# A change to a kernel

A Trainium2 kernel in raw Bass. Each change is traced through the code before it is run; then its result is given, and at the end why.

## The inputs

The reference program's inputs, by name, type and shape:

~~~text
L0_attn_x: float32 [1, 4096, 256]
L0_attn_W_kqv: float32 [256, 768]
L0_ffn_gate_weight: float32 [64, 256]
L0_ffn_e_bias: float32 [64]
L0_ffn_w1: float32 [64, 128, 256]
L0_ffn_w2: float32 [64, 256, 128]
L0_ffn_w3: float32 [64, 128, 256]
L0_ffn_shared_gate: float32 [256, 256]
L0_ffn_shared_up: float32 [256, 256]
L0_ffn_shared_down: float32 [256, 256]
L0_c: float32 [1, 256]
L0_wmod: float32 [256, 1536]
L1_attn_w_q: float32 [16, 16, 16]
L1_attn_w_k: float32 [16, 16, 16]
L1_attn_w_v: float32 [16, 16, 16]
L1_ffn_Wq: float32 [256, 512]
L1_ffn_Wk: float32 [256, 512]
L1_ffn_Wv: float32 [256, 512]
L1_ffn_Wqa: float32 [256, 64]
L1_ffn_Wqb: float32 [64, 512]
L1_ffn_Wka: float32 [256, 64]
L1_ffn_Wkb: float32 [64, 512]
L1_ffn_Wg1a: float32 [256, 16]
L1_ffn_Wg1b: float32 [16, 512]
L1_ffn_bg1: float32 [512]
L1_ffn_Wg2a: float32 [256, 16]
L1_ffn_Wg2b: float32 [16, 512]
L1_ffn_bg2: float32 [512]
L1_ffn_We: float32 [256, 4]
L1_ffn_Wga: float32 [256, 64]
L1_ffn_Wgb: float32 [64, 512]
L1_ffn_norm_w: float32 [64]
L1_ffn_Wo: float32 [512, 256]
L1_c: float32 [1, 256]
L1_wmod: float32 [256, 1536]
~~~

## The kernel

This version passes the check below. Parts that the changes do not touch are left out, as marked.

~~~python
from contextlib import ExitStack, contextmanager
import concourse.bass as bass
from concourse import mybir
P = 128
T = 4096
D = 256
KD = D // P
NT = T // P
CH = 512
NC = T // CH
TC = CH // P
LN_EPS = 1e-5
# ... lines 13 to 21 left out
E = 64
F = 128
FS = 256
CAP = 256
TOPK = 8
NGRP, GE, TOPG = 8, 8, 4
ROUTE_SCALE = 2.5
SLOTS = E * CAP
PAY = D + E
TAKEN = -1e30
SPARE = P
# ... lines 33 to 36 left out
    def sem(name):
        taken.append(nc.alloc_semaphore(prefix + name))
        return taken[-1]
# ... lines 40 to 48 left out
        sem = ctx.enter_context(fresh_semaphores(nc, "mod_"))
# ... lines 50 to 163 left out
def chunk_pairs(body, chunks=NC):
# ... lines 165 to 171 left out
def project_heads(nc, xres, mod, ident, x_in, w_in, q_laid, k_laid, v_aug, k_aux, q_aux):
    with ExitStack() as ctx:
        sb = lambda n, s, d=F32: ctx.enter_context(nc.sbuf_tensor("proj_" + n, s, d))
        pb = lambda n, s, d=F32: ctx.enter_context(nc.psum_tensor("proj_" + n, s, d))
        sem = ctx.enter_context(fresh_semaphores(nc, "proj_"))
# ... lines 177 to 196 left out
        with nc.Block() as block:
            @block.sync
            def _(sp):
                x_view = x_in.rearrange("a (n p) d -> p (a n) d", p=P)
                sp.dma_start(w[:, :, :], w_in.rearrange("(k p) n -> p k n", p=P)).then_inc(w_loaded, 16)
                with sp.Fori(0, NC // 2) as t:
# ... lines 203 to 208 left out
                with sp.Fori(0, NC // 2) as t:
# ... lines 210 to 218 left out
                for i in range(2):
                    for b in range(NB):
                        sp.wait_ge(parts_stored[i][b], 16 * NPART * (NC // 2))
                sp.wait_ge(aux_set, 32)
            @block.gpsimd
            def _(pool):
# ... lines 225 to 230 left out
                with pool.Fori(0, NC // 2) as t:
# ... lines 232 to 235 left out
                for i in range(2):
                    pool.wait_ge(v_stored[i], 16 * (NC // 2))
# ... lines 238 to 317 left out
STEPS = NG * NC
# ... lines 319 to 329 left out
    def __init__(self, eng, semaphore, base=0, passed=None, always=False):
        self.eng, self.semaphore, self.base, self.n, self.passed, self.always = eng, semaphore, base, 0, passed, always
# ... lines 332 to 337 left out
class Routing:
    def __init__(self, keep):
# ... lines 340 to 353 left out
        self.best, self.mask, self.maskb = sb("best", [P, TC, TOPK]), sb("mask", [P, TC, E]), sb("maskb", [P, TC, E], BF16)
        self.wsum, self.ranks = sb("wsum", [P, TC]), sb("ranks", [P, 2, TC, E])
        self.key8, self.none8 = sb("key8", [P, TC, TOPK]), sb("none8", [P, TC, TOPK])
        self.now = sb("now", [P, TC, TOPK], I32)
# ... lines 358 to 382 left out
def normalised_rows(eng, link, r, x, mod):
    h = r.pay[:, :, 0:D]
    for j in range(TC):
        last = eng.tensor_scalar(r.pay[:, j, 0:D], x(j), r.aggr[:, j, 0:1], r.rstd[:, j:j + 1], ALU.subtract, ALU.mult)
    link(last)
    link(eng.tensor_tensor(h, h, every_tile(mod[:, CB, :]), ALU.mult))
    return eng.tensor_tensor(h, h, every_tile(mod[:, SB, :]), ALU.add)
def pair_extremes(dve, link, r, high, low, n):
    (h0, l0), (h1, m1, l1) = (high[0], low[0]), (high[1], high[2], low[1])
    dve.tensor_tensor(h1[:, :, :], h0[:, :, 0:n], h0[:, :, n:2 * n], ALU.max)
    dve.tensor_tensor(m1[:, :, :], h0[:, :, 0:n], h0[:, :, n:2 * n], ALU.min)
    link(dve.tensor_tensor(l1[:, :, :], l0[:, :, 0:n], l0[:, :, n:2 * n], ALU.max))
    link(dve.tensor_tensor(l1[:, :, :], l1[:, :, :], m1[:, :, :], ALU.max))
def group_extremes(dve, link, r):
    link(dve.tensor_tensor(r.biased[:, :, :], r.scores[:, :, :], every_tile(r.bias[:, :]), ALU.add))
    v = r.biased[:, :, :].rearrange("p n (g e) -> p (n g) e", g=NGRP)
    dve.tensor_tensor(r.hi[:, :, :], v[:, :, 0:4], v[:, :, 4:8], ALU.max)
    link(dve.tensor_tensor(r.lo[:, :, :], v[:, :, 0:4], v[:, :, 4:8], ALU.min))
    pair_extremes(dve, link, r, (r.hi, r.hi2, r.mid2), (r.lo, r.lo2), 2)
def group_order(dve, link, r):
    pair_extremes(dve, link, r, (r.hi2, r.hi3, r.mid3), (r.lo2, r.lo3), 1)
    link(dve.tensor_tensor(r.gsum[:, :, :].rearrange("p n (g a) -> p (n g) a", a=1), r.hi3[:, :, :], r.lo3[:, :, :],
                           ALU.add))
    other = r.gsum[:, :, :].unsqueeze(2).to_broadcast([P, TC, NGRP, NGRP])
    own = r.gsum[:, :, :].unsqueeze(3).to_broadcast([P, TC, NGRP, NGRP])
    dve.tensor_tensor(r.ahead[:, :, :, :], other, own, ALU.is_gt)
    return dve.tensor_tensor(r.tied[:, :, :, :], other, own, ALU.is_equal)
def open_groups(eng, link, r):
    link(eng.tensor_tensor(r.tied[:, :, :, :], r.tied[:, :, :, :],
                           r.below[:, :, :].unsqueeze(1).to_broadcast([P, TC, NGRP, NGRP]), ALU.mult))
    link(eng.tensor_tensor(r.ahead[:, :, :, :], r.ahead[:, :, :, :], r.tied[:, :, :, :], ALU.add))
    for w in (4, 2):
        link(eng.tensor_tensor(r.ahead[:, :, :, 0:w], r.ahead[:, :, :, 0:w], r.ahead[:, :, :, w:2 * w], ALU.add))
    link(eng.tensor_tensor(r.rank[:, :, :], r.ahead[:, :, :, 0], r.ahead[:, :, :, 1], ALU.add))
    link(eng.tensor_scalar(r.rank[:, :, :], r.rank[:, :, :], float(TOPG), None, ALU.is_lt))
    return eng.tensor_tensor(r.open[:, :, :].rearrange("p n (g e) -> p n g e", g=NGRP),
                             r.biased[:, :, :].rearrange("p n (g e) -> p n g e", g=NGRP),
                             r.rank[:, :, :].unsqueeze(3).to_broadcast([P, TC, NGRP, GE]), ALU.mult)
def best_experts(dve, link, r):
    for n in range(TC):
        last = dve.max(out=r.best[:, n, :], in_=r.open[:, n, :])
    link(last, held=True)
    for n in range(TC):
        last = dve.match_replace(out=r.picked[:, n, :], in_to_replace=r.best[:, n, :], in_values=r.open[:, n, :],
                                 imm_value=TAKEN)
    link(last)
def expert_mask(dve, r):
    dve.tensor_scalar(r.mask[:, :, :], r.picked[:, :, :], TAKEN, None, ALU.is_equal)
    return dve.tensor_scalar(r.maskb[:, :, :], r.picked[:, :, :], TAKEN, None, ALU.is_equal)
def weight_sums(dve, link, r):
    link(dve.tensor_reduce(r.wsum[:, :], r.pay[:, :, D:D + E], AX, ALU.add))
    link(dve.tensor_scalar_add(r.wsum[:, :], r.wsum[:, :], 1e-20))
    return dve.reciprocal(r.wsum[:, :], r.wsum[:, :])
def weights_and_places(eng, link, r, ahead_here, in_tiles):
    weights = r.pay[:, :, D:D + E]
    base, pos, fits = r.biased, r.picked, r.open
    link(eng.tensor_scalar(r.wsum[:, :], r.wsum[:, :], ROUTE_SCALE, None, ALU.mult))
    eng.tensor_tensor(weights, weights, r.wsum[:, :].unsqueeze(2).to_broadcast([P, TC, E]), ALU.mult)
    link(eng.tensor_tensor(base[:, 1, :], in_tiles[:, 0, :], r.taken[:, :], ALU.add))
    eng.tensor_tensor(pos[:, 0, :], ahead_here[:, 0, :], r.taken[:, :], ALU.add)
    for n in range(2, TC):
        link(eng.tensor_tensor(base[:, n, :], in_tiles[:, n - 1, :], base[:, n - 1, :], ALU.add))
    eng.tensor_tensor(r.taken[:, :], in_tiles[:, TC - 1, :], base[:, TC - 1, :], ALU.add)
    link(eng.tensor_tensor(pos[:, 1:TC, :], ahead_here[:, 1:TC, :], base[:, 1:TC, :], ALU.add))
    link(eng.tensor_scalar(fits[:, :, :], pos[:, :, :], float(CAP), None, ALU.is_lt))
    eng.tensor_tensor(fits[:, :, :], fits[:, :, :], r.mask[:, :, :], ALU.mult)
    link(eng.tensor_tensor(pos[:, :, :], pos[:, :, :], every_tile(r.first_row[:, :]), ALU.add))
    return eng.tensor_tensor(pos[:, :, :], pos[:, :, :], fits[:, :, :], ALU.mult)
def chosen_slots(dve, link, r):
    for n in range(TC):
        last = dve.max(out=r.key8[:, n, :], in_=r.picked[:, n, :])
    link(last)
    link(dve.tensor_scalar(r.none8[:, :, :], r.key8[:, :, :], 0.0, None, ALU.is_equal))
    link(dve.scalar_tensor_tensor(out=r.key8[:, :, :], in0=r.none8[:, :, :], scalar=r.spare[:, 0:1],
                                  in1=r.key8[:, :, :], op0=ALU.mult, op1=ALU.add))
    return dve.tensor_scalar_add(r.now[:, :, :], r.key8[:, :, :], -1.0)
def send_rows(pool, r, x_rows, scattered, pace=None):
    for n in range(TC):
        for k in range(TOPK):
            if pace is not None:
                pace(n * TOPK + k)
            pool.indirect_dma_start(out=x_rows, out_offset=bass.IndirectOffsetOnAxis(
                ap=r.now[:, n, k:k + 1].bitcast(U32), axis=0), in_=r.pay[:, n, :], in_offset=None,
                bounds_check=SLOTS - 1, oob_is_err=False).then_inc(scattered[(n * TOPK + k) % 2], 16)
def routing_constants(pool, r, const_set):
    pool.memset(r.below[:, :, :], 0.0).then_inc(const_set, 1)
    pool.memset(r.prior[:, :], 0.0).then_inc(const_set, 1)
    pool.memset(r.onesb[:, :], 1.0).then_inc(const_set, 1)
    pool.memset(r.taken[:, :], 0.0).then_inc(const_set, 1)
    pool.memset(r.power[:, :], -0.5).then_inc(const_set, 1)
    pool.memset(r.eps[:, :], LN_EPS).then_inc(const_set, 1)
    pool.wait_ge(const_set, 6)
    pool.affine_select(out=r.below[:, :, :], in_=r.below[:, :, :], compare_op=ALU.is_ge, fill=1.0, base=0,
                       pattern=[[-1, NGRP], [1, NGRP]], channel_multiplier=0).then_inc(const_set, 1)
    pool.affine_select(out=r.prior[:, :], in_=r.prior[:, :], compare_op=ALU.is_ge, fill=1.0, base=0,
                       pattern=[[-1, P]], channel_multiplier=1).then_inc(const_set, 1)
    pool.iota(r.first_row[:, :], pattern=[[CAP, E]], base=1, channel_multiplier=0,
              allow_small_or_imprecise_dtypes=True).then_inc(const_set, 1)
# ... lines 481 to 488 stand in the diff
INVERT_AT, DIVIDE_AT, STATS_AT, MEANS_AT = (0, 24), ((0, 27), (0, 30), (0, 33), (0, 36)), (
    (0, 43), (0, 46), (0, 49), (0, 52)), (0, 55)
ONE_MORE_AT, SIGMOID_AT = (1, 26), ((1, 29), (1, 34), (1, 39), (1, 44))
BIASED_AT, HALVES_AT, QUARTERS_AT, SECOND_AT, PAIRS_AT, LAST_SECOND_AT, GROUP_SUM_AT, AHEAD_AT, TIED_AT = (
    (1, 49), (1, 52), (1, 55), (1, 57), (1, 59), (1, 61), (1, 63), (2, 1), (2, 4))
BEST_AT, REPLACE_AT, MASK_AT, MASKB_AT = ((2, 11), (2, 13)), ((2, 15), (2, 18)), (2, 20), (2, 22)
WSUM_AT, WSUM_SAFE_AT, WSUM_INVERSE_AT = (2, 26), (2, 28), (2, 29)
KEYS_AT, NONE_AT, SPARE_AT, NOW_AT = ((2, 40), (2, 42)), (2, 44), (2, 45), (2, 46)
def unit_at(k):
    return AHEAD + 2 * k + 1
def extras_ahead(g, u):
    return sum(1 for xg, xk in EXTRA if xg < g or xg == g and unit_at(xk) < u)
def unit_place(c, g, d, u):
    ahead = g + d - 1
    if isinstance(c, int) and NG * c + ahead < 0:
        return u
    block, row = c + ahead // NG, ahead % NG
    place = UNITS * (NG * c + g + d) + u
    if isinstance(block, int) and block == 0:
        return place
    return place + len(EXTRA) * (block - 1) + extras_ahead(row, u)
def extra_place(c, i):
    g, k = EXTRA[i]
    return UNITS * (NG * c + g + 1) + unit_at(k) + 1 + len(EXTRA) * (c - 1) + i
def extra_behind(c, g, d, u, back):
    ahead = g + d - 1
    for i, (xg, xk) in enumerate(EXTRA):
        if c + ahead // NG >= 1 and xg == ahead % NG and unit_at(xk) + back == u:
            return i
    return None
def extra_buffer(i):
    return (unit_at(EXTRA[i][1]) + 1 + i) % 2
DVE_LINKS, POOL_LINKS = 18, 19
SENT = 16 * TC * TOPK
def bias_attention(nc, q_laid, k_laid, m_rows, v_aug, x_rows, y_rows, hT_rows, xres, mod, ident, r, slots, w_router, e_bias):
    with ExitStack() as ctx:
        sb = lambda n, s, d=F32: ctx.enter_context(nc.sbuf_tensor("attn_" + n, s, d))
        pb = lambda n, s, d=F32: ctx.enter_context(nc.psum_tensor("attn_" + n, s, d))
        sem = ctx.enter_context(fresh_semaphores(nc, "attn_"))
        keys = [sb(f"keys{i}", [P, NPR, T], F32R) for i in range(2)]
        quer = [sb(f"quer{g}", [P, NPR, CH], F32R) for g in range(NG)]
        vals = sb("vals", [P, NT, HG * VW])
        probs = [sb(f"probs{i}", [P, HG, CH]) for i in range(2)]
        zeros = sb("zeros", [P, PAY])
        raw = sb("raw", [P, TC, H0, HD0 + 1])
        mpart = [sb(f"mpart{i}", [P, KB, TC * HG]) for i in range(2)]
        mmax, mrows, mturned = sb("mmax", [P, TC * HG]), sb("mrows", [P, ROWS], F32R), sb("mturned", [P, ROWS])
        ps_max = [pb(f"ps_max{i}", [P, 2, CH]) for i in range(2)]
        ps_exp = [pb(f"ps_exp{i}", [P, CH]) for i in range(EB)]
        ps_out = pb("ps_out", [P, CH])
        half = lambda h: slice(h * HALF, h * HALF + KROWS)
        k_loaded = [[sem(f"k_loaded{i}{b}") for b in range(4)] for i in range(2)]
        q_loaded = [sem(f"q_loaded{g}") for g in range(NG)]
        v_loaded = [sem(f"v_loaded{b}") for b in range(4)]
        unit_summed, unit_read, max_ready, high_ready, low_ready, rows_turned, rows_stored, rows_loaded = (
            sem(n) for n in ("unit_summed", "unit_read", "max_ready", "high_ready", "low_ready", "rows_turned",
                             "rows_stored", "rows_loaded"))
        score_ready, exp_done, pv_done, o_copied, sp_passed, pool_passed, dve_passed = (
            sem(n) for n in ("score_ready", "exp_done", "pv_done", "o_copied", "sp_passed", "pool_passed", "dve_passed"))
        zeros_set, cleared, w_loaded, const_set = (sem(n) for n in ("zeros_set", "cleared", "w_loaded", "const_set"))
        (dve_step, pool_step, heads_set, x_added, stats_set, pay_set, h_stored, extra_read, scored, opened, mask_set,
         weighted, wsum_set, pos_set, slots_set) = (
            sem(n) for n in ("dve_step pool_step heads_set x_added stats_set pay_set h_stored extra_read scored opened mask_set "
                             "weighted wsum_set pos_set slots_set").split())
        scattered = [sem(f"scattered{i}") for i in range(2)]
        LK, LQ, LR = 6 * 16, 6 * 16, 2 * 16
        summed = lambda c, i: extra_place(c, i) + 1
        read = lambda c, i: len(EXTRA) * (c - 1) + i + 1
        with nc.Block() as block:
            @block.sync
            def _(sp):
                def load_keys(g, b):
                    i, n = g % 2, slice(b * QUART * P, (b + 1) * QUART * P)
                    for h in range(2):
                        src = k_laid[g * HG + h:(g + 1) * HG:2, :, n].rearrange("a r n -> r a n")
                        at = h * HALF
                        for to, rows in ((AUX, slice(AUX, LAID)), (LAID, slice(AUX, AUX + HD0)), (0, slice(0, AUX))):
                            sp.dma_start(keys[i][at + to:at + to + rows.stop - rows.start, :, n].bitcast(F32),
                                         src[rows]).then_inc(k_loaded[i][b], 16)
                def load_queries(c, g):
# ... lines 569 to 614 left out
                with sp.Fori(0, NC - 1) as c:
                    for g in range(NG):
                        step(c, g, False)
                for g in range(NG):
                    step(NC - 1, g, True)
            @block.gpsimd
            def _(pool):
# ... lines 622 to 627 left out
                for b in range(SLOTS // step_rows):
                    pool.wait_ge(unit_read, 2 + UNITS + 16 * (b + 1))
                    pool.dma_start(x_rows[b * step_rows:(b + 1) * step_rows, :].rearrange("(p r) d -> p r d", p=P),
                                   zeros[:, :].unsqueeze(1).to_broadcast([P, CLEAR_ROWS, PAY])).then_inc(cleared, 16)
                pool.dma_start(y_rows[SLOTS:SLOTS + SPARE, :], zeros[:, 0:D]).then_inc(cleared, 16)
                pool.wait_ge(cleared, 16 * (SLOTS // step_rows + 1))
                pool.wait_ge(w_loaded, 32)
                def route(c):
# ... lines 636 to 658 left out
                    def two_under_way(i):
                        if i >= 2:
                            hold(pool, scattered[i % 2], SENT // 2 * (c - 1) + 16 * (i // 2), pool_passed)
                    send_rows(pool, r, x_rows, scattered, two_under_way)
                    for i in range(2):
                        hold(pool, scattered[i], SENT // 2 * c, pool_passed)
                    assert link.n == POOL_LINKS, link.n
                with pool.Fori(1, NC) as c:
                    route(c)
            @block.scalar
            def _(act):
# ... lines 670 to 722 left out
                for c in range(1, NC):
# ... lines 724 to 727 left out
            def _(dve):
# ... lines 729 to 909 left out
                for c in range(1, NC - 1):
                    chunk(c)
                chunk(NC - 1, NG - 1)
# ... lines 913 to 917 left out
            def _(pe):
# ... lines 919 to 983 left out
                                               r.wr[:, k, :], start=(k == 0), stop=(k == KD - 1))
                    else:
                        pe.wait_ge(mask_set, c)
                        pe.matmul(ps[:, 0, 0:TC * E], r.prior[:, :], r.maskb[:, :, :], start=True, stop=True)
                        mm = pe.matmul(ps[:, 0, TC * E:2 * TC * E], r.onesb[:, :], r.maskb[:, :, :], start=True, stop=True)
                    mm.then_inc(unit_summed, 1)
                def step(c, g, first=False, left=2, routing=True):
                    before = (c + (g - 1) // NG, (g - 1) % NG)
                    for k in range(NT):
                        u = AHEAD + 2 * k
                        d = 1 if u < UNITS else 2
                        ahead = left >= d
                        u %= UNITS
                        for q in range(2):
                            for h in range(2):
                                score(c, g, k, 2 * q + h)
                                if ahead:
                                    mm = unit_half(c, g, d, u + q, 1 - h)
                            if ahead:
                                mm.then_inc(unit_summed, 1)
                            if k >= 1:
                                products(c, g, k - 1, q)
                            elif not first:
                                products(*before, NT - 1, q)
                        if routing and (g, k) in EXTRA:
                            extra(c, EXTRA.index((g, k)))
                pe.wait_ge(w_loaded, 32)
                pe.wait_ge(const_set, ROUTE_CONSTANTS)
                for u in range(UNITS):
                    unit(0, 0, 0, u)
                for u in range(AHEAD):
                    unit(0, 0, 1, u)
                for g in range(NG):
                    step(0, g, first=g == 0, routing=False)
                for c in range(1, NC - 1):
                    for g in range(NG):
                        step(c, g)
                for g in range(NG):
                    step(NC - 1, g, left=min(2, NG - 1 - g))
                for q in range(2):
                    products(NC - 1, NG - 1, NT - 1, q)
def bias_constants():
    import numpy as np
    def rounded(a):
        bits = a.view(np.uint32)
        return ((bits + 0x7FF + ((bits >> 12) & 1)) & np.uint32(0xFFFFF000)).view(np.float32)
    base = np.float32((2.0 ** 8) ** (1.0 / H0))
    slopes = np.array([np.float32(1.0 / base ** (i + 1)) for i in range(H0)], np.float32)
    bias = slopes[:, None] * (np.arange(T, dtype=np.float32) - np.float32(T - 1))[None, :]
    k_aux = np.zeros((H0, AUX, T), np.float32)
    q_aux = np.zeros((H0, AUX, T), np.float32)
    for h in range(H0):
        pair = h % HG // 2
        k_aux[h, BIAS + 2 * pair:BIAS + 2 * pair + 2] = 1
        rest = bias[h].copy()
        for i in range(BIAS):
            part = rounded(rest)
            k_aux[h, i] = part
            rest = rest - part
    q_aux[:, 0:BIAS] = 1
    return k_aux, q_aux
def shared_expert(nc, xres, mod, ident, hT_rows, x_rows, r, slots, w_gate, w_up, w_down):
    with ExitStack() as ctx:
        sb = lambda n, s, d=F32: ctx.enter_context(nc.sbuf_tensor("disp_" + n, s, d))
        pb = lambda n, s, d=F32: ctx.enter_context(nc.psum_tensor("disp_" + n, s, d))
        sem = ctx.enter_context(fresh_semaphores(nc, "disp_"))
        KF = FS // P
        HB = 3
        last_c = NC - 1
        wg, wu, wd = sb("wg", [P, KD, FS]), sb("wu", [P, KD, FS]), sb("wd", [P, KF, D])
        hs = [sb(f"hs{i}", [P, KD, CH]) for i in range(HB)]
        gate, actT = sb("gate", [P, KF, CH]), sb("actT", [P, KF, CH])
        part = [sb(f"part{m}", [P, 2, D]) for m in range(2)]
        psA = [pb(f"psA{j}", [P, CH]) for j in range(TC)]
        psG, psU = ([pb(f"{n}{b}", [P, CH]) for b in range(KF)] for n in ("psG", "psU"))
        psR, psD = psA[2], psA[0:2]
        h_loaded = [sem(f"h_loaded{i}") for i in range(HB)]
        (w_loaded, o_turned, o_read, dve_step, pool_step, x_added, stats_set, rstd_set, pay_set, h_turned, h_copied,
         r_summed, r_exped, mask_set, rank_summed, weighted, slots_set, gu_summed, gated, act_done, down_summed,
         down_read, shared_added) = (
            sem(n) for n in ("w_loaded o_turned o_read dve_step pool_step x_added stats_set rstd_set pay_set h_turned "
                             "h_copied r_summed r_exped mask_set rank_summed weighted slots_set gu_summed "
                             "gated act_done down_summed down_read shared_added").split())
        scattered = [sem(f"scattered{i}") for i in range(2)]
        last_rows = slice(last_c * TC, NT)
        xrow = lambda j: xres[:, last_c * TC + j, :]
        with nc.Block() as block:
            @block.sync
            def _(sp):
                def load_h(c):
                    sp.dma_start(hs[c % HB][:, :, :], hT_rows[:, :, c * CH:(c + 1) * CH]).then_inc(h_loaded[c % HB], 16)
                load_h(0)
                for w, src in ((wg, w_gate), (wu, w_up), (wd, w_down)):
                    sp.dma_start(w[:, :, :], src.rearrange("(k p) n -> p k n", p=P)).then_inc(w_loaded, 16)
                for c in range(1, HB):
                    load_h(c)
                for c in range(HB, len(SHARED_HERE) - 1):
                    sp.wait_ge(gu_summed, KF * (c - HB + 1))
                    load_h(c)
            @block.gpsimd
            def _(pool):
                link = Chain(pool, pool_step)
                pool.wait_ge(stats_set, 1)
# ... lines 1087 to 1096 stand in the diff
            def _(act):
                def gates(c):
                    act.wait_ge(act_done, KF * c)
                    for b in range(KF):
                        act.wait_ge(gu_summed, KF * c + b + 1)
                        act.activation(gate[:, b, :], psG[b][:, :], ACT.Silu).then_inc(gated, 1)
                gates(0)
                for k in range(KD):
                    act.wait_ge(h_turned, k + 1)
                    act.activation(r.turned()[:, k, :], psA[k][:, :], ACT.Copy).then_inc(h_copied, 1)
                act.wait_ge(r_summed, 1)
                act.activation(r.scores[:, :, :].rearrange("p n e -> p (n e)"), psR[:, 0:TC * E], ACT.Exp,
                               scale=-1.0).then_inc(r_exped, 1)
                for i in range(1, len(SHARED_HERE)):
                    gates(i)
            @block.vector
            def _(dve):
                link = Chain(dve, dve_step)
                def multiply(c):
                    if c:
                        dve.wait_ge(down_summed, 2 * c)
                    for b in range(KF):
                        dve.wait_ge(gated, KF * c + b + 1)
                        dve.tensor_tensor(actT[:, b, :], psU[b][:, :], gate[:, b, :], ALU.mult).then_inc(act_done, 1)
                def add_shared(c):
                    for m in range(2):
                        at = SHARED_HERE[c] * TC + 2 * m
                        rows = xres[:, at:at + 2, :]
                        dve.wait_ge(down_summed, 2 * c + m + 1)
                        dve.tensor_tensor(part[m][:, :, :], psD[m][:, :].rearrange("p (n d) -> p n d", n=2),
                                          mod[:, GB, :].unsqueeze(1).to_broadcast([P, 2, D]),
                                          ALU.mult).then_inc(down_read, 1)
                        dve.wait_ge(down_read, 2 * c + m + 1)
                        dve.tensor_tensor(rows, rows, part[m][:, :, :], ALU.add).then_inc(shared_added, 1)
                for j in range(TC):
                    dve.wait_ge(o_turned, j + 1)
                    last = divide_heads(dve, link, r, j, psA[j][:, :])
                last.then_inc(o_read, 1)
                dve.wait_ge(o_read, 1)
                link(dve.tensor_tensor(r.heads(), r.heads(), every_tile(mod[:, GA, :]), ALU.mult))
                link(dve.tensor_tensor(xres[:, last_rows, :], xres[:, last_rows, :], r.heads(), ALU.add))
                row_statistics(dve, link, r, xrow).then_inc(stats_set, 1)
                dve.wait_ge(rstd_set, 1)
                normalised_rows(dve, link, r, xrow, mod).then_inc(pay_set, 1)
                multiply(0)
                dve.wait_ge(r_exped, 1)
                link(dve.tensor_scalar_add(r.scores[:, :, :], r.scores[:, :, :], 1.0))
                link(dve.reciprocal(r.scores[:, :, :], r.scores[:, :, :]))
                group_extremes(dve, link, r)
                link(group_order(dve, link, r))
                link(open_groups(dve, link, r))
                best_experts(dve, link, r)
                expert_mask(dve, r).then_inc(mask_set, 1)
                dve.wait_ge(mask_set, 1)
                link(dve.tensor_tensor(r.pay[:, :, D:D + E], r.scores[:, :, :], r.mask[:, :, :], ALU.mult))
                link(weight_sums(dve, link, r))
                dve.wait_ge(rank_summed, 1)
                ahead_here, in_tiles = (psA[3][:, i * TC * E:(i + 1) * TC * E].rearrange("p (n e) -> p n e", n=TC)
                                        for i in range(2))
                link(weights_and_places(dve, link, r, ahead_here, in_tiles))
                chosen_slots(dve, link, r).then_inc(slots_set, 1)
                multiply(1)
                for i in range(len(SHARED_HERE) - 2):
                    add_shared(i)
                    multiply(i + 2)
                add_shared(len(SHARED_HERE) - 2)
                add_shared(len(SHARED_HERE) - 1)
            @block.tensor
            def _(pe):
                def gate_up(c):
                    h = r.turned() if SHARED_HERE[c] == last_c else hs[c % HB]
                    if SHARED_HERE[c] != last_c:
                        pe.wait_ge(h_loaded[c % HB], 16 * (c // HB + 1))
                    for b in range(KF):
                        if c:
                            pe.wait_ge(act_done, KF * (c - 1) + b + 1)
                        for w, ps in ((wg, psG[b]), (wu, psU[b])):
                            for k in range(KD):
                                mm = pe.matmul(ps[:, :], w[:, k, b * P:(b + 1) * P], h[:, k, :],
                                               start=(k == 0), stop=(k == KD - 1))
                        mm.then_inc(gu_summed, 1)
                def down(c):
# ... lines 1179 to 1211 left out
                for i in range(2, len(SHARED_HERE)):
                    gate_up(i)
                    down(i - 1)
                down(len(SHARED_HERE) - 1)
def experts(nc, ident, mod, x_rows, y_rows, w13, w2t):
    with ExitStack() as ctx:
        sb = lambda n, s, d=F32: ctx.enter_context(nc.sbuf_tensor("exp_" + n, s, d))
        pb = lambda n, s, d=F32: ctx.enter_context(nc.psum_tensor("exp_" + n, s, d))
        sem = ctx.enter_context(fresh_semaphores(nc, "exp_"))
# ... lines 1221 to 1259 left out
        with nc.Block() as block:
            @block.sync
            def _(sp):
# ... lines 1263 to 1267 left out
                def load_x(e, i):
                    sp.dma_start(x[i][:, :, :], x_rows[bass.ds(e * CAP, CAP), :].rearrange("(c p) d -> p c d", p=P)
# ... lines 1270 to 1388 left out
def rope_attention(nc, xres, slots, y_rows, mod_before, mod, ident, w_blocks, cos_t, sin_t, hT_rows, w_gate, w_up, w_down):
    with ExitStack() as ctx:
        sb = lambda n, s, d=F32: ctx.enter_context(nc.sbuf_tensor("ra_" + n, s, d))
        pb = lambda n, s, d=F32: ctx.enter_context(nc.psum_tensor("ra_" + n, s, d))
        sem = ctx.enter_context(fresh_semaphores(nc, "ra_"))
# ... lines 1394 to 1397 left out
        rows, total = ([sb(f"{n}{i}", s) for i in range(2)] for n, s in (("rows", [P, TOPK, D]), ("total", [P, D])))
# ... lines 1399 to 1433 left out
        before = lambda s: sum(blocks(n) for n in range(s))
        plain = lambda s: before(s) - s
        following = lambda s: s // TC + 1 if s // TC + 1 < NC else None
        tiles = lambda s, b: TC if b < s // TC else s % TC + 1
        with nc.Block() as block:
            @block.sync
            def _(sp):
                def load_h(i):
                    at = SHARED_LATER[i] * CH
# ... lines 1443 to 1448 left out
                for c in range(NC):
# ... lines 1450 to 1453 left out
                    if c == 0:
                        for i in range(2, len(SHARED_LATER)):
# ... lines 1456 to 1458 left out
            def _(pool):
# ... lines 1460 to 1464 left out
                for n in range(NT):
                    if n >= 2:
                        pool.wait_ge(rows_read, n - 1)
                    for k in range(TOPK):
# ... lines 1469 to 1473 left out
            def _(pe):
# ... lines 1475 to 1579 left out
                for i in range(1, len(SHARED_LATER)):
                    gate_up(i)
                    down(i - 1)
                down(len(SHARED_LATER) - 1)
# ... lines 1584 to 1592 left out
            def _(act):
# ... lines 1594 to 1618 left out
                for i in range(len(SHARED_LATER)):
# ... lines 1620 to 1641 left out
            def _(dve):
                link = Chain(dve, step)
                summing = Chain(dve, sum_step)
                def sum_rows(n):
                    dve.wait_ge(gathered[n % 2], 16 * TOPK * (n // 2 + 1))
# ... lines 1647 to 1752 left out
                def add_shared(i):
                    for j in range(TC):
                        n = SHARED_LATER[i] * TC + j
# ... lines 1756 to 1760 left out
                for n in range(TC):
                    if n < len(SHARED_LATER):
                        multiply(n)
                    sum_rows(n)
                    if n + 1 < len(SHARED_LATER):
# ... lines 1766 to 1768 left out
                add_shared(len(SHARED_LATER) - 1)
# ... lines 1770 to 1807 left out
def low_rank(nc, xres, mod, ident, hT_d, low_d, m2_d, emT_d, emask, erw, tri, cen, w_low, w_e):
    with ExitStack() as ctx:
        sb = lambda n, s, d=F32: ctx.enter_context(nc.sbuf_tensor("low_" + n, s, d))
        pb = lambda n, s, d=F32: ctx.enter_context(nc.psum_tensor("low_" + n, s, d))
        sem = ctx.enter_context(fresh_semaphores(nc, "low_"))
# ... lines 1813 to 1834 left out
        with nc.Block() as block:
            @block.sync
            def _(sp):
                sp.dma_start(w[:, :, :, :], w_low).then_inc(w_loaded, 16)
                sp.dma_start(we[:, :, :], w_e.rearrange("(k p) n -> p k n", p=P)).then_inc(w_loaded, 16)
                with sp.Fori(0, NC // 2) as t:
# ... lines 1841 to 1846 left out
                for c in range(NC):
# ... lines 1848 to 1851 left out
                for i in range(2):
                    for done in (hT_stored, low_stored, m2_stored, mask_stored):
                        sp.wait_ge(done[i], 16 * NC // 2)
# ... lines 1855 to 1866 left out
            def _(act):
# ... lines 1868 to 1884 left out
                for c in range(NC):
# ... lines 1886 to 1890 left out
            def _(dve):
                with dve.Fori(0, NC // 2) as t:
# ... lines 1893 to 1899 left out
                dve.wait_ge(e_copied, NC)
# ... lines 1901 to 1914 left out
                for c in range(NC):
# ... lines 1916 to 1923 left out
            def _(pe):
                pe.sem_inc(hT_summed, KD)
                pe.wait_ge(w_loaded, 32)
                with pe.Fori(0, NC // 2) as t:
# ... lines 1928 to 1948 left out
                for c in range(NC):
# ... lines 1950 to 1965 left out
        sem = ctx.enter_context(fresh_semaphores(nc, "gla_"))
# ... lines 1967 to 1991 left out
        sq, on = sb("sq", [P, HL, DK]), sb("on", [P, HL, DK])
# ... lines 1993 to 2466 left out
def program(nc, x, w_kqv, c0, wmod0, w_router, e_bias, w_gate, w_up, w_down, w13, w2t, c1, wmod1, w_rope, cos_t,
            sin_t, w_low, w_experts, w_qkv, w_lora_up, b_g1, b_g2, norm_w, w_o, k_aux, q_aux, out):
    dram = lambda name, shape, dt=F32: nc.dram_tensor(name, shape, dt).ap()
    with ExitStack() as whole:
# ... lines 2471 to 2479 left out
        x_rows, y_rows = dram("x_rows", (SLOTS, PAY)), dram("y_rows", (SLOTS + SPARE, D))
        project_heads(nc, xres, mod[0], ident, x, w_kqv, q_laid, k_laid, v_aug, k_aux, q_aux)
        slots = keep(whole, "slots", [P, NT, TOPK], I32)
        with ExitStack() as ctx:
            r = Routing(lambda n, s, d: keep(ctx, n, s, d))
            bias_attention(nc, q_laid, k_laid, m_rows, v_aug, x_rows, y_rows, hT_rows, xres, mod[0], ident, r, slots,
                           w_router, e_bias)
            shared_expert(nc, xres, mod[0], ident, hT_rows, x_rows, r, slots, w_gate, w_up, w_down)
        experts(nc, ident, mod[0], x_rows, y_rows, w13, w2t)
# ... lines 2489 to 2540 left out
~~~

## The check

Each version is built for the chip and then run in the instruction-level simulator with its race detector on. The run must end, and the outputs must be finite and agree with the reference within bounds. A version can fail by a data race, a semaphore race, a deadlock, NaN or inf, wrong values, a read of memory that it has not written, or a refusal by the build. The simulator fills memory that was never written with NaN and refuses most reads of bytes that still belong to an earlier tile.

## Change 1, to the kernel above

~~~diff
--- before.py
+++ after.py
@@ -481,8 +481,8 @@
     pool.iota(r.spare[:, :], pattern=[[0, 1]], base=SLOTS + 1, channel_multiplier=1,
               allow_small_or_imprecise_dtypes=True).then_inc(const_set, 1)
 ROUTE_CONSTANTS = 10
-SHARED_HERE = (0, 1, 2, 3, NC - 1)
-SHARED_LATER = (4, 5, 6)
+SHARED_HERE = (0, 1, 2, NC - 1)
+SHARED_LATER = (3, 4, 5, 6)
 EXTRA = ((0, 4), (0, 6), (1, 2), (1, 4), (1, 7), (2, 9))
 HEADS, TURN, LOGITS, RANKS = 0, 2, 4, 5
 assert len(EXTRA) % 2 == 0
@@ -1087,10 +1087,10 @@
                 inverse_deviation(pool, link, r).then_inc(rstd_set, 1)
                 pool.wait_ge(slots_set, 1)
                 link(pool.tensor_copy(slots[:, last_rows, :], r.now[:, :, :]))
-                def two_under_way(i):
-                    if i >= 2:
-                        pool.wait_ge(scattered[i % 2], 16 * (i // 2))
-                send_rows(pool, r, x_rows, scattered, two_under_way)
+                def four_under_way(i):
+                    if i >= 4:
+                        pool.wait_ge(scattered[i % 2], 16 * (i // 2 - 1))
+                send_rows(pool, r, x_rows, scattered, four_under_way)
                 for i in range(2):
                     pool.wait_ge(scattered[i], SENT // 2)
             @block.scalar
~~~

### Trace

1. The hunks, in order.
 - `SHARED_HERE` goes from five entries to four, (0, 1, 2, 7), with NC = 4096/512 = 8.
 - `SHARED_LATER` goes from three entries to four, (3, 4, 5, 6). This touches the trip counts and semaphore counts in `shared_expert` and `rope_attention`, buffers `hs`, banks `psG`, `psU`, `psD`, and `xres` rows 12 to 15.
 - In the Pool block of `shared_expert`, `two_under_way` becomes `four_under_way`. The first paced index goes from 2 to 4 and the target from `16 * (i // 2)` to `16 * (i // 2 - 1)`, on `scattered[0]` and `scattered[1]`.

2. Does the shorter list still load the right chunks here? SP issues `load_h(0)`, then `load_h(1)` and `load_h(2)`. The loop `range(HB, len(SHARED_HERE) - 1)` is now range(3, 3) and runs no trip. The removed trip was `load_h(3)` behind `gu_summed >= 2`. PE's `gate_up(c)` uses `hs[c % HB]` for c = 0, 1, 2, each waiting `h_loaded[c] >= 16`, the only increment on that semaphore. For c = 3, `SHARED_HERE[3]` is 7 = `last_c`, so it takes `r.turned()` and waits on no load. No wait is left without its load.

3. Do the three engines agree on four chunks? ACT runs `gates(0)`, then gates 1, 2, 3. DVE runs `multiply(0)`, `multiply(1)`, then two trips of `add_shared(i)` and `multiply(i + 2)`, giving multiply 2 and 3, then `add_shared(2)` and `add_shared(3)`. PE's printed tail runs `gate_up(2)`, `down(1)`, `gate_up(3)`, `down(2)`, `down(3)`. For c = 3, `act_done` targets reach KF*2 + 2 = 6, which multiply 0 to 2 supply. `add_shared(3)` waits `down_summed >= 8`, two per down over four downs. DVE's `multiply(3)` waits `down_summed >= 6`, from downs 0 to 2. The counts close; the body of `down` is left out.

4. Does `rope_attention` take four entries? The DVE loop `for n in range(TC)` has TC = 4 trips and calls `multiply(n)` while n < 4, so it covers multiply 0 to 3. `add_shared(len(SHARED_LATER) - 1)` follows as index 3. PE covers `gate_up(1..3)`, `down(0..2)`, then `down(3)`; ACT loops over four. SP has `range(2, 4)`, two loads instead of one. TC is the largest list length that loop holds, and it is met exactly. The buffer depth and waits of those loads are left out. Chunk 3's addition lands in `xres[:, 12..15, :]` on DVE; the lines that later read those rows are not shown, so no fault is established there.

5. Which DMAs can be in flight on one semaphore after the third hunk? `send_rows` calls `pace(i)` and then issues DMA i with `.then_inc(scattered[i % 2], 16)`, i = n * 8 + k from 0 to 31. Before the change, i = 2 waited `scattered[0] >= 16`, with only DMA 0 issued on it. Every target then equalled everything issued so far on that semaphore.

6. The new loop by hand.
 - i = 0 to 3: no wait. DMAs 0 and 2 are out on `scattered[0]`, 1 and 3 on `scattered[1]`.
 - i = 4: waits `scattered[0] >= 16*(2-1) = 16`, while 32 has been issued by DMAs 0 and 2.
 - i = 17: waits `scattered[1] >= 16*7 = 112`, with DMAs 1 to 15 odd issued, 128 in all.
 - i = 31: waits `scattered[1] >= 16*14 = 224`, with 15 issued, 240.
 Each paced wait sits one whole DMA below the issued total.

7. Can the increments be told apart? The Trainium skill's DMA page says the 16 engines finish independently, and that two DMAs in flight on one semaphore let the later one's early increments fill the earlier one's count; it asks for one semaphore per in-flight slot. At i = 4, some +1s of DMA 0 and some of DMA 2 can reach 16 together. Does a common issuing queue order them? The same page says DMAs through one queue are not ordered in completion. Nothing between DMA 0 and DMA 2 waits: `if i >= 4` skips i = 2. The wait is therefore ambiguous.

8. Is data harmed as well? All sources, `r.pay` and `r.now`, stay fixed during the sends, and the closing waits `scattered[i] >= SENT // 2` are 16*32/2 = 256, equal to 16 sends on each semaphore. Those final waits are exact, so the data arrives whole before the block ends. Spare and clipped rows go out of bounds by `bounds_check` as before. No wrong value or hang follows from the pacing; the ambiguity alone remains.

9. Weighing: the list move balances on every printed line. The pacing wait at i = 4 is met by increments of DMA 0 or DMA 2 on any schedule, with nothing ordering the two, and the race detector is on. The forecast is a semaphore race on `scattered[0]`, first at i = 4 in `shared_expert`.

Verdict before the run: it fails with a semaphore race (chance of passing: 8 in 100).

### Result

The version failed with a semaphore race.

~~~text
SemaphoreRace: Pool (I-43064) waits for semaphore $126 disp_scattered0 >= 16, which can be met by Pool (I-43052) (incremented it to 16) and also by Pool (I-43058) (incremented it to 32): on hardware the wait may pass after either.
~~~

## Trying a fix

Step 7 of the trace found it: `disp_scattered0 >= 16` at I-43064 is the wait of `i = 4`, and I-43052 and I-43058 are sends 0 and 2. A repair must give each of the four sends in flight its own semaphore.

~~~diff
--- before.py
+++ after.py
@@ -464,5 +464,5 @@
             pool.indirect_dma_start(out=x_rows, out_offset=bass.IndirectOffsetOnAxis(
                 ap=r.now[:, n, k:k + 1].bitcast(U32), axis=0), in_=r.pay[:, n, :], in_offset=None,
-                bounds_check=SLOTS - 1, oob_is_err=False).then_inc(scattered[(n * TOPK + k) % 2], 16)
+                bounds_check=SLOTS - 1, oob_is_err=False).then_inc(scattered[(n * TOPK + k) % len(scattered)], 16)
 def routing_constants(pool, r, const_set):
     pool.memset(r.below[:, :, :], 0.0).then_inc(const_set, 1)
@@ -1065,5 +1065,5 @@
                              "h_copied r_summed r_exped mask_set rank_summed weighted slots_set gu_summed "
                              "gated act_done down_summed down_read shared_added").split())
-        scattered = [sem(f"scattered{i}") for i in range(2)]
+        scattered = [sem(f"scattered{i}") for i in range(4)]
         last_rows = slice(last_c * TC, NT)
         xrow = lambda j: xres[:, last_c * TC + j, :]
@@ -1090,8 +1090,8 @@
                 def four_under_way(i):
                     if i >= 4:
-                        pool.wait_ge(scattered[i % 2], 16 * (i // 2 - 1))
+                        pool.wait_ge(scattered[i % 4], 16 * (i // 4))
                 send_rows(pool, r, x_rows, scattered, four_under_way)
-                for i in range(2):
-                    pool.wait_ge(scattered[i], SENT // 2)
+                for i in range(4):
+                    pool.wait_ge(scattered[i], SENT // 4)
             @block.scalar
             def _(act):
~~~

Before send `i`, `16 * (i // 4)` equals all that was issued on `scattered[i % 4]`, and send `i` follows the wait. Eight sends per semaphore end at 128 = `SENT // 4`. `bias_attention` keeps two semaphores, so `len(scattered)` leaves its sends unchanged. Two more semaphores are taken, which likely fit. The larger risk is the four-entry `SHARED_LATER` in `rope_attention`, whose load waits are left out and may hide a second fault. A pass is more likely than not. Chance of passing: 80 in 100.

The patched version passed the check.

The run confirms the patch, though not on a chip. It cures the fault: four sends still run ahead, each on its own semaphore, and both lists keep four entries. It gives up only two more semaphores, which the build accepted. `rope_attention` with four entries also ran through, so the guess that its left-out load waits might hide a second fault did not come true. No hunk was tested alone. Separate semaphores are one repair and not the only one, as the "must" above has it: the old targets, equal to all that was issued, would also remove this race, with two sends in flight instead of four.

## Why change 1 failed

The hazard that decides is the one from the Trainium skill's DMA page in step 7. A wait can pick out some of the sends on a semaphore only if the increments of every other send come after the wait, or after the increments that it counts; at `i = 4` those of send 2 are ordered after neither. Before the change the pacing protected these lines: each wait asked for everything issued so far on its semaphore, and the next send there came after it.

On a chip (not run) the wait could pass with neither DMA complete, but it only paces. `r.pay` and `r.now` stay unchanged, and the final wait for 256, all 16 sends per semaphore, is exact. Data is therefore safe by the code; whether looser pacing strains the Pool descriptor ring is not settled.

The trace in hindsight. The forecast was right. Step 7 decided it, with the count in step 6; the other counts there and in step 8 hold too: 112 of 128 at i = 17, 224 of 240 at i = 31, and 256 for 16 sends. Steps 3 and 4 rested partly on left-out lines: the body of `down`, the loads in `rope_attention`, and the later readers of `xres` rows 12 to 15. The patched version keeps the new `SHARED_HERE` and `SHARED_LATER` and passes, which settles those doubts for the check.

To carry over. When a change lets more DMAs run ahead on shared semaphores, compare each wait's target with all increments that may reach that semaphore before the wait passes; if the target is smaller and the uncounted increments are not ordered after the counted ones, give each in-flight slot its own semaphore or wait for the whole total.
